# A change to a kernel

A Trainium2 kernel in raw Bass. Each change is traced through the code before it is run; then its result is given, and at the end why.

## The kernel

This version passes the check below. Parts that the changes do not touch are left out, as marked.

~~~python
import concourse.bass as bass
from concourse import mybir
from contextlib import ExitStack
F32, I32, BF16 = mybir.dt.float32, mybir.dt.int32, mybir.dt.bfloat16
ALU = mybir.AluOpType
ACT = mybir.ActivationFunctionType
AX = mybir.AxisListType
N, F, E = 12500, 128, 200000
H, HD, KINDS, EC = 4, 32, 3, 64
NP, NW, WB = 128, 98, 7
NWIN = NW // WB
NPAIR = NWIN // 2
NPAD = NP * NW
N_TAIL = N - NP * (NW - 1)
TE = 128
FULL, REM = E // TE, E % TE
HB = 16
NPASS = -(-(FULL + 1) // (2 * HB))
# ... lines 19 to 28 left out
RW = F + 2 * H
TW = F + H + KINDS * H
# ... lines 31 to 35 left out
BUCKETS, DUMMY, TENS, PACK = 100, 98, 10, 8
GROUP_TILES = 4
GROUP = GROUP_TILES * TE
NGROUP = NT * TE // GROUP + BUCKETS + 4
SUM_W = F + 2
# ... lines 41 to 43 left out
        self.sem, self.base = sem, 0
    def at(self, n):
        return self.base + n
    def close(self, n):
        self.base += n
# ... lines 49 to 59 left out
def build(nc, a, out, ctx):
    def sb(name, shape, dt=F32, at=ctx):
        return at.enter_context(nc.sbuf_tensor(name, shape, dt))
# ... lines 63 to 102 left out
    stored = [count(f"stored{s}") for s in range(2)]
    tab_stored = [count(f"tab_stored{s}") for s in range(2)]
    gathered = [count(f"gathered{s}") for s in range(4)]
    idx_ready = [count(f"idx_ready{s}") for s in range(4)]
    onehot_ready = [count(f"onehot_ready{s}") for s in range(2)]
    sums_ready = [count(f"sums_ready{s}") for s in range(2)]
    evacuated = [count(f"evacuated{s}") for s in range(2)]
    scattered = [count(f"scattered{k}") for k in range(SLOTS)]
    window_in = [count(f"window_in{s}") for s in range(2)]
    nodes_in = [count(f"nodes_in{k}") for k in range(NWIN)]
# ... lines 113 to 117 left out
    pause = count("pause")
    setup_dma = count("setup_dma")
# ... lines 120 to 192 left out
        def _(dve):
            nc.vector.memset(edge_i[:, 0, CHT:NCH, :], int(PAD_DST))
            nc.vector.memset(edge_i[:, 1, CHT:NCH, :], 0)
        @block.sync
        def _(sp):
            for t, s in loads:
                full = t[:, :] if len(t.shape) == 2 else t[:, :, :]
                sp.dma_start(full, s, allow_slow_non_contiguous=True).then_inc(setup_dma.sem, 16)
            setup_dma.close(16 * len(loads))
            sp.wait_ge(setup_dma.sem, setup_dma.at(0))
    with nc.Block() as block:
        @block.gpsimd
        def _(pool):
            for k in range(SLOTS):
                pool.dma_start(primed[4 + k:5 + k, :], zeros[0:1, 0:1]).then_inc(scattered[k].sem, 16)
            for k in scattered:
                k.close(16)
                pool.wait_ge(k.sem, k.at(0))
# ... lines 211 to 226 left out
        def _(act):
            act.wait_ge(c["dve_setup"].sem, c["dve_setup"].at(2))
            nc.scalar.activation(bn1_scale[:, :], bn1_shift[:, :], ACT.Sqrt)
            nc.scalar.activation(bn2_scale[:, :], bn2_shift[:, :], ACT.Sqrt).then_inc(c["act_setup"].sem, 1)
# ... lines 231 to 287 left out
        def _(pe):
            pe.wait_ge(c["dve_setup"].sem, c["dve_setup"].at(1))
            for k in range(NCH):
                for j, s in enumerate((edge_f[:, 0, k, :], edge_f[:, 1, k, :], ranks[:, k, :])):
                    n = 3 * k + j
                    if n >= 8:
                        pe.wait_ge(c["x_turned_out"].sem, c["x_turned_out"].at(n - 7))
                    nc.tensor.transpose(bank(n % 8)[:, 0:128], s, ident[:, :]).then_inc(c["pe_setup"].sem, 1)
        @block.sync
        def _(sp):
            sp.wait_ge(c["dve_setup"].sem, c["dve_setup"].at(2))
            sp.dma_start(keys.rearrange("(c p) k -> p c k", p=128), key_out[:, :, :]).then_inc(setup_dma.sem, 16)
            sp.dma_start(starts_d.rearrange("(c p) k -> p c k", p=128), marks[:, :, :]).then_inc(setup_dma.sem, 16)
            setup_dma.close(32)
            sp.wait_ge(setup_dma.sem, setup_dma.at(0))
# ... lines 303 to 358 left out
        def _(pe):
            pe.wait_ge(c["pool_setup"].sem, c["pool_setup"].at(1))
            for k in range(2):
                for q in range(4):
                    nc.tensor.matmul(bank(4 * k + q)[:, 0:WIDE], pick[:, k, :], dst_T[:, q * WIDE:(q + 1) * WIDE],
                                     start=True, stop=True).then_inc(c["pe_setup"].sem, 1)
            for q in range(4):
                pe.wait_ge(c["x_turned_out"].sem, c["x_turned_out"].at(q + 1))
                nc.tensor.matmul(bank(4 + q)[:, 0:WIDE], pick[:, 1, :], rank_T[:, q * WIDE:(q + 1) * WIDE],
                                 start=True, stop=True).then_inc(c["normed_turned"].sem, 1)
# ... lines 369 to 420 left out
    before = sb("before", [NP, NP], at=work)
# ... lines 422 to 430 left out
    with nc.Block() as block:
# ... lines 432 to 454 left out
        def _(act):
            with act.Fori(0, NPAIR) as i:
                for s in range(2):
                    for j in range(DVE_WINDOWS, WB):
                        w = bass.ds((2 * i + s) * WB + j, 1)
                        ins = nc.scalar.activation(bank(4, 4)[0:NP, 0:NT], first_bc[0:NP, :], ACT.Sign, bias=node_half[:, w],
                                                   scale=-1.0, accum_out=tiles_at[:, w]).then_inc(act_chain.sem, 1)
                        act.wait_ge(act_chain.sem, act_chain.at((2 * i + s) * (WB - DVE_WINDOWS) + j - DVE_WINDOWS + 1))
                    act.sem_inc(half_searched.sem, 1)
        @block.vector
        def _(dve):
# ... lines 466 to 508 left out
            def compare(i, s):
                n = 2 * i + s
                histogram(n)
                dve.wait_ge(gathered[s].sem, gathered[s].at(16 * WB * (i + 1)))
# ... lines 513 to 582 left out
        def _(sp):
            for n, k in enumerate((*stored, *tab_stored)):
                sp.dma_start(primed[n:n + 1, :], zeros[0:1, 0:1]).then_inc(k.sem, 16)
                k.close(16)
                sp.wait_ge(k.sem, k.at(0))
            sp.wait_ge(setup_dma.sem, setup_dma.at(0))
    with nc.Block() as block:
        @block.scalar
        def _(act):
            nc.scalar.activation(dinv[:, :], dinv[:, :], ACT.Sqrt)
# ... lines 593 to 610 left out
    def load_nodes(eng, tile, t, k, sem):
        if whole(t, k):
            eng.dma_start(tile, node_rows(t, k)).then_inc(sem, 16)
        else:
            first = k * WB * NP
            eng.dma_start(tile[:, 0:WB - 1, :], t[first:first + (WB - 1) * NP, :].rearrange("(w p) f -> p w f", p=NP)
                          ).then_inc(sem, 16)
            eng.dma_start(tile[0:N_TAIL, WB - 1, :], t[N - N_TAIL:N, :]).then_inc(sem, 16)
    def store_nodes(eng, t, k, tile, sem):
        if whole(t, k):
            eng.dma_start(node_rows(t, k), tile).then_inc(sem, 16)
        else:
            first = k * WB * NP
            eng.dma_start(t[first:first + (WB - 1) * NP, :].rearrange("(w p) f -> p w f", p=NP), tile[:, 0:WB - 1, :]
                          ).then_inc(sem, 16)
            eng.dma_start(t[N - N_TAIL:N, :], tile[0:N_TAIL, WB - 1, :]).then_inc(sem, 16)
    def moves(t, k):
        return 1 if whole(t, k) else 2
    def rows(t):
# ... lines 630 to 634 left out
    def node_table(kind, x_in, tab_in, tab_out):
        buf = ExitStack()
# ... lines 637 to 689 left out
            def _(dve):
                if messages:
                    nc.vector.memset(rows_in[:, NW - 1, :], 0.0).then_inc(c["dve_setup"].sem, 1)
        with nc.Block() as block:
            @block.sync
            def _(sp):
                if messages:
                    sp.wait_ge(c["dve_setup"].sem, c["dve_setup"].at(1))
                for k in range(NWIN):
                    load_nodes(sp, rows_in[:, columns(k), :], source, k, nodes_in[k].sem)
                if messages:
                    sp.wait_ge(c["gate_ready"].sem, c["gate_ready"].at(1))
                    for first in range(0, BUCKETS, 20):
                        _, at = nc.values_load_multi_w_load_instructions(
                            last_rows_i[0:1, first:first + 20], engines=(mybir.EngineType.SP,), min_val=0,
                            max_val=(NGROUP - 1) * GROUP)
# ... lines 706 to 732 left out
            def _(pe):
                def turn(k):
                    if messages:
                        pe.wait_ge(nodes_in[k].sem, nodes_in[k].at(16 * moves(source, k)))
# ... lines 737 to 796 left out
            def _(dve):
                def scaled(k):
                    dve.wait_ge(rows_in_sem[k].sem, rows_in_sem[k].at(16 * WB))
                    dve.wait_ge(nodes_in[k].sem, nodes_in[k].at(16 * moves(source, k)))
# ... lines 801 to 808 left out
                for k in range(NWIN):
# ... lines 810 to 815 left out
                    else:
# ... lines 817 to 820 left out
                        dve.sem_inc(c["table_out"].sem, 1)
# ... lines 822 to 836 left out
    def node_layer(kind, x_in, x_out, tab_in, tab_out, sums_in=None):
        buf = ExitStack()
# ... lines 839 to 868 left out
            def _(dve):
                if not whole(x_in, NWIN - 1):
                    nc.vector.memset(xb[:, NW - 1, :], 0.0).then_inc(c["dve_setup"].sem, 1)
        with nc.Block() as block:
            @block.sync
            def _(sp):
                def load_own(k):
                    load_nodes(sp, own[:, k % 2, :, :], tab_in, k, window_in[k % 2].sem)
                if not whole(x_in, NWIN - 1):
                    sp.wait_ge(c["dve_setup"].sem, c["dve_setup"].at(1))
                for k in range(NWIN):
                    load_nodes(sp, xb[:, columns(k), :], x_in, k, nodes_in[k].sem)
                    if k < 2 and has_own:
                        load_own(k)
                for k in range(NWIN):
# ... lines 884 to 890 left out
                    store_nodes(sp, x_out, k, nx[:, k % 2, :, :], stored[k % 2].sem)
# ... lines 892 to 894 left out
                for s in range(2):
                    sp.wait_ge(stored[s].sem, stored[s].at(16 * (NPAIR + s * (moves(x_out, NWIN - 1) - 1))))
                    if has_table:
                        sp.wait_ge(tab_stored[s].sem, tab_stored[s].at(16 * NPAIR))
            if has_agg:
                @block.gpsimd
                def _(pool):
                    for w in range(NW):
                        nc.gpsimd.indirect_dma_start(agg[:, w, :], None, run_rows,
                                                     bass.IndirectOffsetOnAxis(ap=node_row[:, w:w + 1], axis=0)
                                                     ).then_inc(rows_in_sem[w // WB].sem, 16)
                    if kind == "L2b":
                        for w in range(NW):
                            if w % WB == 0:
                                pool.wait_ge(c["table_out"].sem, c["table_out"].at(w // WB + 1))
                            nc.gpsimd.indirect_dma_start(kd_edge, bass.IndirectOffsetOnAxis(ap=spot[:, w:w + 1], axis=0),
                                                         kd_node[:, w, :], None).then_inc(gathered[2].sem, 16)
                        pool.wait_ge(gathered[2].sem, gathered[2].at(16 * NW))
            @block.tensor
            def _(pe):
                def update(k):
                    if kind == "L0":
                        pe.wait_ge(nodes_in[k].sem, nodes_in[k].at(16 * moves(x_in, k)))
# ... lines 918 to 967 left out
            def _(act):
# ... lines 969 to 985 left out
                for k in range(NWIN):
# ... lines 987 to 995 left out
                    act.wait_ge(stored[k % 2].sem, stored[k % 2].at(16 * (k // 2)))
# ... lines 997 to 1004 left out
            def _(dve):
                def update(k):
# ... lines 1007 to 1010 left out
                    if has_agg:
                        dve.wait_ge(nodes_in[k].sem, nodes_in[k].at(16 * moves(x_in, k)))
# ... lines 1013 to 1021 left out
                    if kind == "L1":
                        ch.link(nc.vector.tensor_tensor(now, by_window(degree, k), rows(m["nb2_rows"]), ALU.mult))
                        nc.vector.scalar_tensor_tensor(now, xk, 2.0, now, ALU.mult, ALU.add).then_inc(c["batch_done"].sem, 1)
                    if kind == "L2b":
                        dve.wait_ge(window_in[k % 2].sem, window_in[k % 2].at(16 * (k // 2 + 1)))
                        ch.link(nc.vector.tensor_tensor(now, agg_of(k), own[:, k % 2, :, :], ALU.add))
                        dve.sem_inc(c["agg_scaled"].sem, 1)
                        ch.link(nc.vector.tensor_tensor(now, now, by_window(dinv, k), ALU.mult))
                        ch.link(nc.vector.tensor_tensor(now, now, rows(m["gcn_b2_rows"]), ALU.add))
                        nc.vector.tensor_tensor(now, now, xk, ALU.add).then_inc(c["product_out"].sem, 1)
                    if kind == "L3":
# ... lines 1033 to 1036 left out
                        nc.vector.tensor_tensor(now, xk, rows(m["bout_rows"]), ALU.add).then_inc(c["batch_done"].sem, 1)
# ... lines 1038 to 1048 left out
                def add_product(k):
                    now = res_of(k)
                    dve.wait_ge(c["product"].sem, c["product"].at(k + 1))
                    if kind == "L0":
                        ins = nc.vector.tensor_tensor(now, pM, rows(m["b2_rows"]), ALU.add)
# ... lines 1054 to 1058 left out
                def norm(k):
                    ch = Chain(dve, norm_chain, per_norm, k)
                    now = res_of(k)
                    if kind in ("L0", "L2b"):
                        dve.wait_ge(c["activated"].sem, c["activated"].at(k + 1))
                        if kind == "L0":
                            dve.wait_ge(nodes_in[k].sem, nodes_in[k].at(16 * moves(x_in, k)))
# ... lines 1066 to 1080 left out
                def table(k):
# ... lines 1082 to 1084 left out
                    if kind == "L0":
                        ins = nc.vector.tensor_tensor(tk, pV, rows(m["nb1_rows"]), ALU.add)
# ... lines 1087 to 1105 left out
        for k in range(NWIN):
            nodes_in[k].close(16 * moves(x_in, k))
# ... lines 1108 to 1111 left out
        if kind == "L2b":
            gathered[2].close(16 * NW)
        for s in range(2):
            if has_own:
                window_in[s].close(16 * NPAIR)
            stored[s].close(16 * (NPAIR + s * (moves(x_out, NWIN - 1) - 1)))
            tab_stored[s].close(16 * NPAIR * has_table)
        ran = ["variance", "deviation", "scaled", "normed"]
        ran += {"L0": ["x_turned", "x_turned_out", "agg_scaled", "activated", "exponent"], "L1": ["batch_done"],
                "L2b": ["activated", "agg_scaled"], "L3": ["batch_done", "exponent", "exponent_out", "agg_scaled"]}[kind]
        ran += ["agg_turned", "agg_turned_out", "product"] * has_product + ["product_out"]
        ran += ["normed_turned", "normed_turned_out", "table_product", "table_out"] * has_table
        for k in ran:
            c[k].close(n)
        update_chain.close(per_update * n)
        norm_chain.close(per_norm * n)
    GT, GROUPS = 4, NT // 4
    UT = 8
    def wait(eng, semaphore, n):
        if not isinstance(n, int) or n > 0:
            eng.wait_ge(semaphore.sem, semaphore.at(n))
    run_view = runs.rearrange("(r t) f -> r t f", t=NT)
    def halves(i, s):
        return bass.ds((2 * i + s) * HB, HB)
    def edge_pass(name, tab_in):
        buf = ExitStack()
        got = sb(name + "_got", [TE, 4, UT, F], at=buf)
        onehot = sb(name + "_onehot", [TE, 4, UT, TE], at=buf)
        sums = sb(name + "_sums", [TE, 2, HB, F], at=buf)
# ... lines 1141 to 1160 stand in the diff
                    n = 4 * i + v
                    wait(dve, sums_ready[0], 2 * n - 6)
                    dve.sem_inc(pause.sem, 1)
                    tiles = bass.ds(n * UT, UT)
                    nc.vector.tensor_copy(idx4[:, v, :], src_T[:, tiles]).then_inc(idx_ready[v].sem, 1)
                    nc.vector.tensor_copy(onehot[:, v, :, TE - 1], in_last[:, tiles])
                    nc.vector.tensor_copy(rank4[:, v, :], rank_T[:, tiles]).then_inc(dve_chain.sem, 1)
                    dve.wait_ge(dve_chain.sem, dve_chain.at(n + 1))
                    nc.vector.tensor_tensor(onehot[:, v, :, 0:TE - 1],
                                            numbers[:, 0:TE - 1].unsqueeze(1).to_broadcast([TE, UT, TE - 1]),
                                            rank4[:, v, :].unsqueeze(2).to_broadcast([TE, UT, TE - 1]), ALU.is_equal
                                            ).then_inc(onehot_ready[0].sem, 1)
                for v in range(4):
                    unit(0, v)
                with dve.Fori(1, NPASS) as i:
                    for v in range(4):
# ... lines 1177 to 1197 stand in the diff
                    for v in range(4):
                        s = v // 2
                        if v % 2 == 0:
                            act.wait_ge(stored[s].sem, stored[s].at(16 * i))
                        for q in range(2):
                            act.wait_ge(sums_ready[0].sem, sums_ready[0].at(2 * (4 * i + v) + q + 1))
# ... lines 1204 to 1220 stand in the diff
        for s in range(2):
            stored[s].close(16 * NPASS)
        dve_chain.close(4 * NPASS)
        buf.close()
    def source_pass(sums_in, from_one):
        buf = ExitStack()
        rows_in = sb("rows_in", [TE, 4, UT, F], at=buf)
        onehot = sb("s_onehot", [TE, 4, UT, TE], BF16, at=buf)
        of_bucket = sb("of_bucket", [TE, 4, UT, BUCKETS], BF16, at=buf)
        up_to = sb("up_to", [TE, TE], BF16, at=buf)
        ones_b = sb("ones_b", [TE, TE], BF16, at=buf)
        ident_b = sb("ident_b", [TE, TE], BF16, at=buf)
        pick_last = sb("pick_last", [TE, TE], at=buf)
        turned_hot = sb("turned_hot", [TE, 2, 4, TE], at=buf)
        to_send = sb("to_send", [TE, 4, UT, AW], at=buf)
        picked = sb("s_picked", [TE, 2, 4, BUCKETS], at=buf)
        pos = sb("pos", [TE, 4, UT], at=buf)
        pos_i = sb("pos_i", [TE, 4, UT], I32, at=buf)
        rank4 = sb("s_rank", [TE, 4, UT], at=buf)
        hi4 = sb("s_hi", [TE, 4, UT], at=buf)
        hot_ready, of_ready = onehot_ready
        cum_ready, cum_read, carry_ready = c["ea_turned"], c["ea_out"], c["hid_ready"]
        rows_ready, rows_out = sums_ready[0], evacuated[0]
        rows_loaded = nodes_in[0:4]
# ... lines 1245 to 1258 left out
            def _(dve):
                nc.vector.tensor_copy(ident_b[:, :], ident[:, :])
        def cum(q):
            return bank(q)[:, 0:4 * BUCKETS].rearrange("p (t b) -> p t b", b=BUCKETS)
        with nc.Block() as block:
            @block.sync
            def _(sp):
                def unit(i, v):
                    n = 4 * i + v
                    wait(sp, rows_ready, 2 * n - 6)
                    sp.sem_inc(pause.sem, 1)
                    _, places = nc.values_load_multi_w_load_instructions(
                        tile_place[0:1, bass.ds(n * UT, UT)], engines=(mybir.EngineType.SP,), min_val=0, max_val=N)
                    for t, at in enumerate(places):
                        sp.dma_start(rows_in[:, v, t, :], by_run[bass.ds(at, TE), :]).then_inc(rows_loaded[v].sem, 16)
                for v in range(4):
                    unit(0, v)
                with sp.Fori(1, NPASS) as i:
                    for v in range(4):
                        unit(i, v)
            @block.vector
            def _(dve):
                PER = 5
                def unit(i, v):
                    n = 4 * i + v
                    ch = Chain(dve, dve_chain, PER, n)
                    tiles = bass.ds(n * UT, UT)
                    nc.vector.tensor_copy(hi4[:, v, :], hi_T[:, tiles])
                    ch.link(nc.vector.tensor_copy(rank4[:, v, :], rank_T[:, tiles]))
# ... lines 1288 to 1292 left out
                    dve.sem_inc(pause.sem, 1)
# ... lines 1294 to 1298 left out
                    dve.sem_inc(pause.sem, 1)
                    for q in range(2):
                        dve.wait_ge(carry_ready.sem, carry_ready.at(2 * n + q + 1))
                        dve.sem_inc(pause.sem, 1)
                        nc.vector.tensor_tensor(picked[:, q, :, :], cum(q), of_bucket[:, v, 4 * q:4 * q + 4, :], ALU.mult
                                                ).then_inc(cum_read.sem, 1)
                    for q in range(2):
                        dve.wait_ge(cum_read.sem, cum_read.at(2 * n + q + 1))
                        dve.sem_inc(pause.sem, 1)
                        ch.link(nc.vector.tensor_reduce(pos[:, v, 4 * q:4 * q + 4], picked[:, q, :, :], AX.X, ALU.add))
                    dve.wait_ge(scattered[v].sem, scattered[v].at(16 * UT * i))
                    dve.sem_inc(pause.sem, 1)
                    ch.link(nc.vector.tensor_copy(to_send[:, v, :, F], lo_T[:, tiles]))
                    ch.link(nc.vector.tensor_copy(pos_i[:, v, :], pos[:, v, :]))
                    dve.sem_inc(idx_ready[v].sem, 1)
                    assert ch.n == PER
                for v in range(4):
                    unit(0, v)
                with dve.Fori(1, NPASS) as i:
                    for v in range(4):
                        unit(i, v)
                dve_chain.close(PER * 4 * NPASS)
            @block.tensor
            def _(pe):
                def unit(i, v):
                    n = 4 * i + v
                    pe.wait_ge(of_ready.sem, of_ready.at(n + 1))
                    pe.sem_inc(pause.sem, 1)
                    for q in range(2):
                        wait(pe, cum_read, 2 * n + q - 1)
                        pe.wait_ge(carry_ready.sem, carry_ready.at(2 * n + q))
                        pe.sem_inc(pause.sem, 1)
# ... lines 1331 to 1337 left out
                    for q in range(2):
                        wait(pe, counts_out, 2 * n + q - 1)
                        pe.sem_inc(pause.sem, 1)
# ... lines 1341 to 1345 left out
                    for q in range(2):
                        pe.wait_ge(counts_out.sem, counts_out.at(2 * n + q + 1))
                        wait(pe, rows_out, 2 * n + q - 1)
                        pe.sem_inc(pause.sem, 1)
# ... lines 1350 to 1353 left out
                for v in range(4):
                    unit(0, v)
                with pe.Fori(1, NPASS) as i:
                    for v in range(4):
                        unit(i, v)
            @block.scalar
            def _(act):
                def unit(i, v):
# ... lines 1362 to 1375 left out
                for v in range(4):
                    unit(0, v)
                with act.Fori(1, NPASS) as i:
                    for v in range(4):
                        unit(i, v)
            @block.gpsimd
            def _(pool):
# ... lines 1383 to 1385 left out
                with pool.Fori(0, NPASS) as i:
                    for v in range(4):
                        pool.wait_ge(idx_ready[v].sem, idx_ready[v].at(i + 1))
                        pool.wait_ge(rows_out.sem, rows_out.at(2 * (4 * i + v) + 2))
                        pool.sem_inc(pause.sem, 1)
                        for t in range(UT):
                            nc.gpsimd.indirect_dma_start(by_source, bass.IndirectOffsetOnAxis(ap=pos_i[:, v, t:t + 1], axis=0),
# ... lines 1393 to 1395 left out
        for v in range(4):
            scattered[v].close(16 * UT * NPASS)
            rows_loaded[v].close(16 * UT * NPASS)
            idx_ready[v].close(NPASS)
# ... lines 1400 to 1404 left out
    def source_sums(sums_in, from_one):
        buf = ExitStack()
# ... lines 1407 to 1413 left out
        hot_ready, sum_ready, sum_read = onehot_ready[0], sums_ready[0], evacuated[0]
        rows_loaded = nodes_in[0:RINGS]
# ... lines 1416 to 1420 left out
            def _(dve):
                nc.vector.tensor_copy(numbers, from_one[:, :])
        with nc.Block() as block:
            @block.sync
            def _(sp):
                def unit(i, v):
                    n = RINGS * i + v
                    wait(sp, sum_ready, n - RINGS + 1)
                    sp.dma_start(rows_in[:, v, :, :], group_rows[:, bass.ds(n * GU, GU), :]).then_inc(rows_loaded[v].sem, 16)
                for v in range(RINGS):
                    unit(0, v)
                with sp.Fori(1, LAPS) as i:
                    for v in range(RINGS):
                        unit(i, v)
            @block.vector
            def _(dve):
                def compare(i, v):
# ... lines 1438 to 1440 left out
                    dve.sem_inc(pause.sem, 1)
# ... lines 1442 to 1447 left out
                with dve.Fori(1, LAPS) as i:
# ... lines 1449 to 1451 left out
            def _(act):
                def unit(i, v):
                    n = RINGS * i + v
                    act.wait_ge(sum_ready.sem, sum_ready.at(n + 1))
                    wait(act, added, GU * (n - 1))
                    nc.scalar.activation(part[:, v % 2, :, :].rearrange("p (b g) f -> p b (g f)", g=2),
                                         bank(2 * (v % 2), 2).rearrange("p (b f) -> p b f", b=2)[:, :, 0:2 * SUM_W], ACT.Copy
                                         ).then_inc(sum_read.sem, 1)
# ... lines 1460 to 1465 left out
            def _(pool):
                def add(n, parity):
                    _, at = nc.values_load_multi_w_load_instructions(
                        sum_at[0:1, bass.ds(n * GU, GU)], engines=(mybir.EngineType.Pool,), min_val=0,
                        max_val=(BUCKETS - 1) * SUM_W)
                    pool.wait_ge(sum_read.sem, sum_read.at(n + 1))
                    pool.sem_inc(pause.sem, 1)
                    for g in range(GU):
# ... lines 1474 to 1476 left out
                        pool.sem_inc(pause.sem, 1)
# ... lines 1478 to 1481 left out
            def _(pe):
                def unit(i, v):
# ... lines 1484 to 1486 left out
                    pe.sem_inc(pause.sem, 1)
# ... lines 1488 to 1504 left out
    def border_pass(name):
        buf = ExitStack()
# ... lines 1507 to 1513 left out
        with nc.Block() as block:
            @block.sync
            def _(sp):
                sp.dma_start(lasts[:, :, :], last_rows).then_inc(window_in[0].sem, 16)
                sp.dma_start(firsts[:, :, :], first_rows).then_inc(loaded[0].sem, 16)
                sp.wait_ge(c["residual"].sem, c["residual"].at(1))
                sp.dma_start(first_rows, firsts[:, :, :]).then_inc(stored[0].sem, 16)
                sp.wait_ge(stored[0].sem, stored[0].at(16))
            @block.tensor
            def _(pe):
                pe.wait_ge(window_in[0].sem, window_in[0].at(16))
                for k in range(BC):
                    ins = nc.tensor.transpose(bank(k // 4)[:, (k % 4) * BP:(k % 4 + 1) * BP], lasts[:, k, :], ident[0:BP, 0:BP])
                ins.then_inc(c["x_turned"].sem, 1)
                pe.wait_ge(c["normed"].sem, c["normed"].at(1))
                for k in range(BC):
                    ins = nc.tensor.transpose(bank(4 + k // 4)[0:BP, (k % 4) * F:(k % 4 + 1) * F],
                                              carried[:, k * BP:(k + 1) * BP], ident[:, :])
                ins.then_inc(c["normed_turned"].sem, 1)
# ... lines 1533 to 1556 left out
    def message_pass(tab_in):
        buf = ExitStack()
# ... lines 1559 to 1568 left out
            def _(dve):
                nc.vector.memset(time_f[:, CHT:NCH, :], 0.0)
        with nc.Block() as block:
            @block.sync
            def _(sp):
# ... lines 1574 to 1579 left out
                sp.dma_start(time_parts.rearrange("k (c p e) -> p k c e", p=128, e=TE)[:, 0, :, :], time_b[:, 0, :, :]).then_inc(stored[0].sem, 16)
                sp.dma_start(time_parts.rearrange("k (c p e) -> p k c e", p=128, e=TE)[:, 1, :, :], time_b[:, 1, :, :]).then_inc(stored[0].sem, 16)
                sp.dma_start(time_parts.rearrange("k (c p e) -> p k c e", p=128, e=TE)[:, 2, :, :], time_b[:, 2, :, :]).then_inc(stored[0].sem, 16)
                sp.dma_start(wt_parts.rearrange("k f -> (k f)").unsqueeze(0), wt_b[:, :, :].rearrange("p k f -> p (k f)")).then_inc(stored[0].sem, 16)
                sp.wait_ge(stored[0].sem, stored[0].at(64))
# ... lines 1585 to 1604 left out
        got = sb("m_got", [TE, 4, UT, F], at=buf)
        onehot = sb("m_onehot", [TE, 8, GT, TE], at=buf)
        sums = sb("m_sums", [TE, 8, GT, F], at=buf)
# ... lines 1608 to 1613 left out
        idx4 = sb("idx4", [TE, 4, UT], I32, at=buf)
# ... lines 1615 to 1633 left out
        with nc.Block() as block:
            @block.gpsimd
            def _(pool):
                with pool.Fori(0, NPASS) as i:
                    for v in range(4):
                        pool.wait_ge(idx_ready[v].sem, idx_ready[v].at(i + 1))
                        pool.sem_inc(pause.sem, 1)
                        for t in range(UT):
                            nc.gpsimd.indirect_dma_start(got[:, v, t, :], None, tab_in, bass.IndirectOffsetOnAxis(
                                ap=idx4[:, v, t:t + 1], axis=0)).then_inc(gathered[v].sem, 16)
            @block.tensor
            def _(pe):
                def step(i, u):
                    if there(i, u, 4):
# ... lines 1648 to 1650 left out
                        wait(pe, evacuated[0], g - 1)
# ... lines 1652 to 1654 left out
                        ins.then_inc(sums_ready[0].sem, 1)
# ... lines 1656 to 1675 left out
                    if there(i, u, 0):
                        g, r = group(i, u, 0)
                        s = r // 4
                        if r % 4 == 0:
                            pe.wait_ge(loaded[s].sem, loaded[s].at(32 * (i + 1)))
                            if isinstance(i, int) and i == LAST and s == 1:
                                pe.wait_ge(setup_dma.sem, setup_dma.at(16))
                        wait(pe, c["ea_out"], g)
                        pe.sem_inc(pause.sem, 1)
# ... lines 1685 to 1692 left out
            def _(act):
                def step(i, u):
                    if there(i, u, 4):
                        g, r = group(i, u, 4)
                        if r % 4 == 0:
                            s = r // 4
                            act.wait_ge(stored[s].sem, stored[s].at(16 * ((i if u >= 4 else i - 1))))
                        wait(act, sums_ready[0], g + 1)
                        nc.scalar.activation(sums[:, r, :, :].rearrange("p t f -> p (t f)"), bank(5 + r % 2), ACT.Copy
                                             ).then_inc(evacuated[0].sem, 1)
# ... lines 1703 to 1721 left out
            def _(dve):
                def numbers(i, v, unit):
                    wait(dve, sums_ready[0], 2 * unit - 6)
                    dve.sem_inc(pause.sem, 1)
                    nc.vector.tensor_copy(idx4[:, v, :], src_T[:, bass.ds(unit * UT, UT)]).then_inc(idx_ready[v].sem, 1)
                def step(i, u):
                    if u % 2 == 0 and there(i, u, 0):
                        unit = 4 * i + u // 2
                        if not (isinstance(unit, int) and unit + 1 >= 4 * NPASS):
                            numbers(i, (u // 2 + 1) % 4, unit + 1)
                    if u % 2 == 0 and there(i, u, 2):
                        unit = 4 * i + (u - 2) // 2
                        wait(dve, onehot_ready[0], 2 * unit - 6)
                        dve.sem_inc(pause.sem, 1)
# ... lines 1736 to 1738 left out
                        dve.wait_ge(dve_chain.sem, dve_chain.at(unit + 1))
                    if there(i, u, 3):
                        g, r = group(i, u, 3)
                        if r % 2 == 0:
                            dve.wait_ge(gathered[r // 2].sem, gathered[r // 2].at(16 * UT * ((i + 1) if u >= 3 else i)))
# ... lines 1744 to 1746 left out
                    if there(i, u, 2):
# ... lines 1748 to 1753 left out
                        wait(dve, sums_ready[0], g - 7)
# ... lines 1755 to 1767 left out
            def _(sp):
                def load(i, s):
                    h = 2 * i + s
                    wait(sp, c["gate_ready"], 4 * h - 4)
                    if isinstance(h, int) and h == 2 * NPASS - 1:
# ... lines 1773 to 1775 left out
                        sp.dma_start(ea[0:REM, s, whole, :], attr[FULL * TE:E, :]).then_inc(setup_dma.sem, 16)
# ... lines 1777 to 1781 left out
                def store(i, s):
                    h = 2 * i + s
                    sp.wait_ge(evacuated[0].sem, evacuated[0].at(4 * (h + 1)))
                    sp.dma_start(run_view[:, bass.ds(h * HB, HB), :], sums[:, 4 * s:4 * s + 4, :, :].rearrange("p g t f -> p (g t) f")
                                 ).then_inc(stored[s].sem, 16)
# ... lines 1787 to 1801 left out
                for s in range(2):
                    sp.wait_ge(stored[s].sem, stored[s].at(16 * NPASS))
# ... lines 1804 to 1819 left out
    def attention_setup():
        kd_T = sb("kd_T", [TE, H, NT], at=att)
        kind_T = sb("kind_T", [TE, KINDS, NT], at=att)
        buf = ExitStack()
# ... lines 1824 to 1831 left out
        with nc.Block() as block:
            @block.vector
            def _(dve):
                nc.vector.memset(type_i[:, CHT:NCH, :], 0).then_inc(c["dve_setup"].sem, 1)
                ch = Chain(dve, dve_chain)
                dve.wait_ge(loaded[0].sem, loaded[0].at(16))
                ch.link(nc.vector.tensor_scalar(key_in[:, :], key_in[:, :], float(N - 1), None, ALU.min))
                nc.vector.tensor_copy(first_i[:, :], key_in[:, :])
                dve_chain.close(ch.n)
            @block.sync
            def _(sp):
                sp.dma_start(key_in[:, :].unsqueeze(2), keys.rearrange("(c p) k -> p c k", p=128)[:, :, 0:1],
                             allow_slow_non_contiguous=True).then_inc(loaded[0].sem, 16)
                sp.dma_start(keep[:, :, :], starts_d.rearrange("(c p) k -> p c k", p=128)).then_inc(setup_dma.sem, 16)
                sp.dma_start(kd_rows.rearrange("(w p) h -> p w h", p=NP), kd_node[:, :, :]).then_inc(setup_dma.sem, 16)
# ... lines 1847 to 1849 left out
                sp.dma_start(type_i[:, 0:CHT, :], v[0:whole].rearrange("(c p e) -> p c e", c=CHT, p=128)).then_inc(setup_dma.sem, 16)
                sp.dma_start(type_i[0:CHR, CHT, :], v[whole:whole + rest].rearrange("(p e) -> p e", e=TE)).then_inc(setup_dma.sem, 16)
                sp.dma_start(type_i[CHR:CHR + 1, CHT, 0:REM], v[FULL * TE:E].rearrange("(p e) -> p e", p=1)).then_inc(setup_dma.sem, 16)
                setup_dma.close(80)
                sp.wait_ge(setup_dma.sem, setup_dma.at(0))
        c["dve_setup"].close(1)
        loaded[0].close(16)
        with nc.Block() as block:
            @block.gpsimd
            def _(pool):
                for k in range(NCH):
                    nc.gpsimd.indirect_dma_start(first_kd[:, k, :], None, kd_rows, bass.IndirectOffsetOnAxis(
                        ap=first_i[:, k:k + 1], axis=0)).then_inc(gathered[0].sem, 16)
                pool.wait_ge(gathered[0].sem, gathered[0].at(16 * NCH))
            @block.vector
            def _(dve):
                ch = Chain(dve, dve_chain)
                ch.link(nc.vector.tensor_copy(type_f[:, :, :], type_i[:, :, :]))
                nc.vector.tensor_scalar(keep[:, :, :], keep[:, :, :], 1.0 / FAR, 1.0, ALU.mult, ALU.add
                                        ).then_inc(c["dve_setup"].sem, 1)
                dve_chain.close(ch.n)
            @block.sync
            def _(sp):
                sp.dma_start(natural[:, :, :, :], kd_edge[0:NCH * TE * TE, :].rearrange("(c p e) h -> p c e h", p=128, e=TE)
                             ).then_inc(loaded[0].sem, 16)
                sp.wait_ge(loaded[0].sem, loaded[0].at(16))
# ... lines 1876 to 1900 left out
            def _(pe):
                for k in range(NCH):
                    s = k % 2
                    pe.wait_ge(c["normed"].sem, c["normed"].at(k + 1))
                    wait(pe, c["x_turned_out"], k - 1)
                    for h in range(H):
                        nc.tensor.transpose(bank(2 * s)[:, h * TE:(h + 1) * TE], held_kd[:, s, h, :], ident[:, :])
                    nc.tensor.transpose(bank(2 * s + 1)[:, 0:TE], type_f[:, k, :], ident[:, :]).then_inc(c["x_turned"].sem, 1)
# ... lines 1909 to 1912 left out
    def attention_pass(kd_T, kind_T):
        buf = ExitStack()
        HT = H * HB
        got = sb("a_got", [TE, 3, HB, TW], at=buf)
# ... lines 1917 to 1919 left out
        sums = sb("a_sums", [TE, 2, HB, RW], at=buf)
# ... lines 1921 to 1932 left out
        TRIPS = 2 * NPASS // 6
# ... lines 1934 to 1939 left out
        with nc.Block() as block:
            @block.gpsimd
            def _(pool):
                def half(n, u, lap3, lap2):
                    g = u % 3
                    pool.wait_ge(idx_ready[g].sem, idx_ready[g].at(lap3 + 1))
                    pool.sem_inc(pause.sem, 1)
                    for t in range(HB):
                        nc.gpsimd.indirect_dma_start(got[:, g, t, :], None, table3, bass.IndirectOffsetOnAxis(
                            ap=idx3[:, g, t:t + 1], axis=0)).then_inc(gathered[g].sem, 16)
                drive(pool, half)
            @block.vector
            def _(dve):
# ... lines 1953 to 1957 left out
                def half(n, u, lap3, lap2):
                    s, g = u % 2, u % 3
                    tiles = bass.ds(n * HB, HB)
# ... lines 1961 to 2077 left out
        buf = ExitStack()
# ... lines 2079 to 2103 left out
            def _(pool):
                ch = Chain(pool, pool_chain)
                ch.link(nc.gpsimd.memset(head_of[:, :], 1.0))
                ch.link(nc.gpsimd.affine_select(out=head_of[:, :], in_=head_of[:, :], compare_op=ALU.is_ge, fill=0.0, base=0,
                                                pattern=[[1, F]], channel_multiplier=-HD))
                ch.link(nc.gpsimd.affine_select(out=head_of[:, :], in_=head_of[:, :], compare_op=ALU.is_gt, fill=0.0, base=HD,
                                                pattern=[[-1, F]], channel_multiplier=HD))
                pool_chain.close(ch.n)
            @block.sync
            def _(sp):
                sp.dma_start(lasts[:, :, :], last_rows).then_inc(window_in[0].sem, 16)
                sp.wait_ge(window_in[0].sem, window_in[0].at(16))
                sp.dma_start(firsts[:, :, :], first_rows).then_inc(loaded[0].sem, 16)
                sp.wait_ge(loaded[0].sem, loaded[0].at(16))
# ... lines 2118 to 2122 left out
                def _(pe):
                    for first_bank, wide, f0, _ in pieces:
                        for k in range(BC):
                            ins = nc.tensor.transpose(bank(first_bank + k // 4)[0:wide, (k % 4) * BP:(k % 4 + 1) * BP],
                                                      lasts[:, k, f0:f0 + wide], ident[0:BP, 0:BP])
                        ins.then_inc(c["x_turned"].sem, 1)
                @block.vector
                def _(dve):
                    for n, (first_bank, wide, f0, dest) in enumerate(pieces):
                        dve.wait_ge(c["x_turned"].sem, c["x_turned"].at(n + 1))
                        nc.vector.memset(dest[:, 0:1], 0.0)
                        for k in range(4):
                            w = min(4 * BP, NT - k * 4 * BP)
                            nc.vector.tensor_copy(dest[:, 1 + k * 4 * BP:1 + k * 4 * BP + w], bank(first_bank + k)[0:wide, 0:w])
# ... lines 2137 to 2169 left out
            def _(act):
                act.wait_ge(c["exponent"].sem, c["exponent"].at(1))
                nc.scalar.activation(alpha[:, :], alpha[:, :], ACT.Exp)
                nc.scalar.activation(beta[:, :], beta[:, :], ACT.Exp).then_inc(c["exponent_out"].sem, 1)
            @block.tensor
            def _(pe):
                pe.wait_ge(c["normed"].sem, c["normed"].at(1))
                for k, s_ in enumerate((alpha, beta)):
                    for q in range(4):
                        nc.tensor.matmul(bank(4 * k + q)[:, 0:WIDE], head_of[:, :], s_[:, q * WIDE:(q + 1) * WIDE],
                                         start=True, stop=True).then_inc(c["product"].sem, 1)
# ... lines 2181 to 2184 left out
            def _(pe):
                for k in range(BC):
                    nc.tensor.transpose(bank(k // 4)[0:BP, (k % 4) * F:(k % 4 + 1) * F], carried[:, k * BP:(k + 1) * BP], ident[:, :])
                    nc.tensor.transpose(bank(4)[0:BP, k * H:(k + 1) * H], carried_d[:, k * BP:(k + 1) * BP], ident[0:H, 0:H])
                    ins = nc.tensor.transpose(bank(5)[0:BP, k * H:(k + 1) * H], carried_m[:, 1 + k * BP:1 + (k + 1) * BP], ident[0:H, 0:H])
                ins.then_inc(c["x_turned"].sem, 1)
# ... lines 2191 to 2215 left out
            def _(act):
                act.wait_ge(c["exponent"].sem, c["exponent"].at(1))
                nc.scalar.activation(own_f[:, :, :], own_f[:, :, :], ACT.Exp)
                nc.scalar.activation(carry_f[:, :, :], carry_f[:, :, :], ACT.Exp).then_inc(c["exponent_out"].sem, 1)
            @block.sync
            def _(sp):
                sp.wait_ge(c["residual"].sem, c["residual"].at(1))
                sp.dma_start(first_rows, firsts[:, :, :]).then_inc(stored[0].sem, 16)
                sp.wait_ge(stored[0].sem, stored[0].at(16))
# ... lines 2225 to 2266 left out
~~~

## The check

Each version is built for the chip and then run in the instruction-level simulator with its race detector on. The run must end, and the outputs must be finite and agree with the reference within bounds. A version can fail by a data race, a semaphore race, a deadlock, NaN or inf, wrong values, a read of memory that it has not written, or a refusal by the build. The simulator fills memory that was never written with NaN and refuses most reads of bytes that still belong to an earlier tile.

## Change 1, to the kernel above

~~~diff
--- before.py
+++ after.py
@@ -1141,20 +1141,38 @@
         idx4 = sb(name + "_idx", [TE, 4, UT], I32, at=buf)
         rank4 = sb(name + "_rank", [TE, 4, UT], at=buf)
         numbers = bank(7)[:, 0:TE]
+        TRIPS, PART = NPASS // 2, TE // 8
+        by_row = sb(name + "_by_row", [TE, 2, F], at=buf)
+        row_src = sb(name + "_row_src", [1, TRIPS, TE], I32, at=buf)
+        row_in = nodes_in[4:12]
         with nc.Block() as block:
             @block.vector
             def _(dve):
                 nc.vector.tensor_copy(numbers, iota_run[:, :])
+            @block.sync
+            def _(sp):
+                for j in range(TRIPS):
+                    first = (4 * (2 * j + 2) + 3) * UT * TE
+                    sp.dma_start(row_src[0:1, j, :], a["src"][first:first + TE].rearrange("(o e) -> o e", o=1)
+                                 ).then_inc(setup_dma.sem, 16)
+                setup_dma.close(16 * TRIPS)
+                sp.wait_ge(setup_dma.sem, setup_dma.at(0))
         with nc.Block() as block:
             @block.gpsimd
             def _(pool):
-                with pool.Fori(0, NPASS) as i:
+                def unit(i, v, first=0):
+                    pool.wait_ge(idx_ready[v].sem, idx_ready[v].at(i + 1))
+                    pool.sem_inc(pause.sem, 1)
+                    for t in range(first, UT):
+                        nc.gpsimd.indirect_dma_start(got[:, v, t, :], None, tab_in, bass.IndirectOffsetOnAxis(
+                            ap=idx4[:, v, t:t + 1], axis=0)).then_inc(gathered[v].sem, 16)
+                for v in range(4):
+                    unit(0, v)
+                with pool.Fori(0, TRIPS) as j:
                     for v in range(4):
-                        pool.wait_ge(idx_ready[v].sem, idx_ready[v].at(i + 1))
-                        pool.sem_inc(pause.sem, 1)
-                        for t in range(UT):
-                            nc.gpsimd.indirect_dma_start(got[:, v, t, :], None, tab_in, bass.IndirectOffsetOnAxis(
-                                ap=idx4[:, v, t:t + 1], axis=0)).then_inc(gathered[v].sem, 16)
+                        unit(2 * j + 1, v)
+                    for v in range(4):
+                        unit(2 * j + 2, v, int(v == 3))
             @block.vector
             def _(dve):
                 def unit(i, v):
@@ -1177,21 +1195,29 @@
                         unit(i, v)
             @block.tensor
             def _(pe):
-                def unit(i, v):
+                def unit(i, v, rows, fewer, slot=None):
                     n = 4 * i + v
                     pe.wait_ge(onehot_ready[0].sem, onehot_ready[0].at(n + 1))
-                    pe.wait_ge(gathered[v].sem, gathered[v].at(16 * UT * (i + 1)))
+                    pe.wait_ge(gathered[v].sem, gathered[v].at(16 * (UT * (i + 1) - fewer)))
+                    if rows is not None:
+                        for q in range(8):
+                            pe.wait_ge(row_in[q].sem, row_in[q].at(16 * PART * (rows + 1)))
                     wait(pe, evacuated[0], 2 * n - 2)
                     for t in range(UT):
+                        tile = by_row[:, slot, :] if rows is not None and t == 0 else got[:, v, t, :]
                         ins = nc.tensor.matmul(bank(2 * (v % 2) + t // 4)[:, (t % 4) * F:(t % 4 + 1) * F], onehot[:, v, t, :],
-                                               got[:, v, t, :], start=True, stop=True)
+                                               tile, start=True, stop=True)
                         if t % 4 == 3:
                             ins.then_inc(sums_ready[0].sem, 1)
                 for v in range(4):
-                    unit(0, v)
-                with pe.Fori(1, NPASS) as i:
-                    for v in range(4):
-                        unit(i, v)
+                    unit(0, v, None, 0)
+                with pe.Fori(0, TRIPS // 2) as j:
+                    for h in range(2):
+                        r = 2 * j + h
+                        for v in range(4):
+                            unit(2 * r + 1, v, None, r if v == 3 else 0)
+                        for v in range(4):
+                            unit(2 * r + 2, v, r if v == 3 else None, r + 1 if v == 3 else 0, h)
             @block.scalar
             def _(act):
                 with act.Fori(0, NPASS) as i:
@@ -1204,17 +1230,33 @@
                             first = (v % 2) * UT + 4 * q
                             nc.scalar.activation(sums[:, s, first:first + 4, :].rearrange("p t f -> p (t f)"),
                                                  bank(2 * (v % 2) + q), ACT.Copy).then_inc(evacuated[0].sem, 1)
+                        if v % 2:
+                            act.wait_ge(evacuated[0].sem, evacuated[0].at(4 * (2 * i + s + 1)))
+                            act.dma_start(run_view[:, halves(i, s), :], sums[:, s, :, :]).then_inc(stored[s].sem, 16)
+                for s in range(2):
+                    act.wait_ge(stored[s].sem, stored[s].at(16 * NPASS))
             @block.sync
             def _(sp):
-                with sp.Fori(0, NPASS) as i:
-                    for s in range(2):
-                        sp.wait_ge(evacuated[0].sem, evacuated[0].at(4 * (2 * i + s + 1)))
-                        sp.dma_start(run_view[:, halves(i, s), :], sums[:, s, :, :]).then_inc(stored[s].sem, 16)
-                for s in range(2):
-                    sp.wait_ge(stored[s].sem, stored[s].at(16 * NPASS))
+                def tile(j, slot):
+                    for q in range(8):
+                        _, nodes = nc.values_load_multi_w_load_instructions(
+                            row_src[0:1, j, q * PART:(q + 1) * PART].rearrange("o a e -> o (a e)"),
+                            engines=(mybir.EngineType.SP,), min_val=0, max_val=N - 1)
+                        for e, node in enumerate(nodes):
+                            p = q * PART + e
+                            sp.dma_start(by_row[p:p + 1, slot, :], tab_in[bass.ds(node, 1), :]).then_inc(row_in[q].sem, 16)
+                for h in range(2):
+                    tile(slice(h, h + 1), h)
+                with sp.Fori(1, TRIPS // 2) as j:
+                    for h in range(2):
+                        r = 2 * j + h
+                        sp.wait_ge(sums_ready[0].sem, sums_ready[0].at(2 * (4 * (2 * r - 2) + 4)))
+                        tile(bass.ds(r, 1), h)
         for v in range(4):
             idx_ready[v].close(NPASS)
-            gathered[v].close(16 * UT * NPASS)
+            gathered[v].close(16 * (UT * NPASS - (TRIPS if v == 3 else 0)))
+        for q in range(8):
+            row_in[q].close(16 * PART * TRIPS)
         onehot_ready[0].close(4 * NPASS)
         sums_ready[0].close(8 * NPASS)
         evacuated[0].close(8 * NPASS)
~~~

### Trace

1. Hunks in order.
 - Hunk 1 adds `TRIPS, PART`, SBUF `by_row` [128, 2, F] and `row_src` [1, TRIPS, 128] I32, and `row_in = nodes_in[4:12]`. An SP block loads `row_src` from `a["src"]` on `setup_dma`. The Pool loop is re-cut so that unit (2j+2, 3) skips t = 0.
 - Hunk 2 changes the PE unit: a smaller `gathered[3]` count, eight waits on `row_in[q]`, and t = 0 of some units read from `by_row`.
 - Hunk 3 moves the `sums` stores from SP to the scalar queue. SP now fetches single rows of `tab_in` into `by_row` at register-held addresses. The `close` calls follow.

2. Constants. E = 200000, so FULL = 1562 and REM = 64. NPASS = ceil(1563/32) = 49, TRIPS = 24, PART = 16. Units run n = 4i + v from 0 to 195.

3. Does `row_src` stay inside the edges? `first = (4 * (2 * j + 2) + 3) * UT * TE`. For j = 0 the tile is 11 * 8 = 88, edges 11264 to 11391. For j = 23 the tile is 195 * 8 = 1560, edges 199680 to 199807, below 200000. All 128 entries are written before the wait `setup_dma.at(0)`, which follows `close(16 * TRIPS)` and therefore asks for all 24 loads. The count closes. The dtype and shape of `a["src"]`, and the construction of `src_T`, are in left-out lines.

4. Pool trips. Pass 0 runs before the loop. Trip 0 does passes 1 and 2, trip 23 does passes 47 and 48, 49 passes in all. Unit (2j+2, 3) issues t = 1..7, so `gathered[3]` after pass 2r+1 is 16 * (8 * (2r+2) - r), and after pass 2r+2 it is 16 * (8 * (2r+3) - (r+1)). PE passes `fewer` = r and r + 1. For r = 0 these are 256 and 368; for r = 23 the last is 16 * (392 - 24) = 5888, which is also the `close`. The counts agree.

5. Could `gathered[v]` be met by a later unit's gathers? The next gather on slot v waits for `idx_ready[v]`, and DVE raises that after `wait(dve, sums_ready[0], 2 * n - 6)`, that is 2(n-4)+2: unit n-4 has been fully multiplied. So only one unit is in flight per `gathered[v]`, and the same wait protects `got` and `idx4`. Closed.

6. PE trips. Pass 0, then j = 0..11 with h = 0, 1 gives r = 0..23 and passes 1..48. Tile r is read at unit (2r+2, 3) from slot h = r mod 2. SP prologue: `tile(slice(h, h + 1), h)` fills tiles 0 and 1. SP loop j = 1..11 fills r = 2..23 into the same slot parity. Rows and slots match.

7. Can SP overwrite a slot before PE has read it? For tile r it waits for `sums_ready` 2 * (4 * (2r-2) + 4). Tile r-2 is read in unit n = 4(2r-2)+3, after which the count is 2(n+1), the same number. At r = 2 it is 24, reached by unit 11, where tile 0 is read. The write-after-read order of `by_row` closes.

8. Is each PE wait on `row_in` met only by its own tile's rows? The fetch is `sp.dma_start(by_row[p:p+1, slot, :], ...).then_inc(row_in[q].sem, 16)`, with q chosen by partition alone. PE waits `row_in[q].at(16 * PART * (rows + 1))`: 256 for tile 0, 512 for tile 1.
 In the prologue SP issues 16 copies on `row_in[0]` for tile 0, then those for q = 1..7, then 16 more on `row_in[0]` for tile 1. No wait for completion stands between them. Up to 32 copies, worth 512, can thus be in flight on one semaphore while PE waits for 256.
 The value 256 could be made of 15 copies of slot 0 and one of slot 1, or of partial increments of many. Nothing in that wait names slot 0.

9. Does issue on one SP queue order them? The Trainium skill, on DMA, says that completion is not FIFO per issuing engine, and that with two DMAs in flight on one semaphore an intermediate threshold can pass before the earlier data has landed; it prescribes one semaphore per in-flight slot. Here the eight semaphores divide the partitions, while both slots share each of them. The order of issue therefore does not close the question.

10. Does the steady state repair it? At r = 2 SP waits for `sums_ready` 24, after tile 0 is consumed. Tile 1, waited for at 512 in unit (4, 3), may still be in flight when tile 2's copies add to the same `row_in[q]`. A middle trip, r = 12, has the same overlap with tile 11, waited for at 16 * 16 * 12 = 3072. Only the final wait, 6144 for r = 23, has no later copies behind it. So 23 of the 24 tile waits per q can be met by different increments.

11. Contrast with the neighbouring rings. `rows_loaded[v]`, `gathered[v]` and `stored[s]` each belong to one slot, which is refilled only after consumption, as in step 5. `row_in` breaks that property.

12. Stores on the scalar queue. After v = 1 and v = 3, `act.wait_ge(evacuated[0].sem, evacuated[0].at(4 * (2 * i + s + 1)))` covers the eight units' worth of tiles written so far in that half (4 evacuations per half), so the store reads finished `sums`. The engine's own completion is waited for rather than assumed. The next write of half s waits for `stored[s].at(16 * i)`, one store per pass. The final waits are 16 * NPASS. Closed. The removed SP block's waits all reappear here.

13. Legality. Row copies run DRAM to SBUF with matching 128-element fp32 rows, provided `tab_in` has F columns, which its use with `got` implies. The 16-value register loads are smaller than the 20-value ones elsewhere. The matmul's moving operand `by_row[:, slot, :]` is [128, 128] in SBUF with a constant slot. `rearrange("o a e -> o (a e)")` merges a size-1 axis; the builder's treatment is not printed. SBUF grows by 1024 + 12288 = 13312 bytes per partition; the total cannot be formed from the printed lines.

14. Weighing. Indices, gather counts, slot reuse and stores all agree. The one fault is the wait of step 8: increments for both `by_row` slots on one `row_in[q]`, with an intermediate threshold. It exists from tile 0 on, whatever the timing, because both prologue tiles are issued with no completion wait between them. A detector should report it as a wait that different increments can meet. Stale rows read by the matmul would be its consequence on an unlucky schedule and rank behind it. The forecast is a semaphore race.

Verdict before the run: it fails with a semaphore race (chance of passing: 9 in 100).

### Result

The version failed with a semaphore race.

~~~text
SemaphoreRace: PE (I-12842) waits for semaphore $130 nodes_in4 >= 304, which can be met by SP (I-13313) (incremented it to 64), SP (I-13318) (incremented it to 80), SP (I-13323) (incremented it to 96), SP (I-13328) (incremented it to 112), SP (I-13333) (incremented it to 128), SP (I-13338) (incremented it to 144), SP (I-13343) (incremented it to 160), SP (I-13348) (incremented it to 176), SP (I-13353) (incremented it to 192), SP (I-13358) (incremented it to 208), SP (I-13363) (incremented it to 224), SP (I-13368) (incremented it to 240), SP (I-13373) (incremented it to 256), SP (I-13378) (incremented it to 272), SP (I-13383) (incremented it to 288), SP (I-13388) (incremented it to 304) and also by SP (I-13348) (incremented it to 176), SP (I-13353) (incremented it to 192), SP (I-13358) (incremented it to 208), SP (I-13363) (incremented it to 224), SP (I-13368) (incremented it to 240), SP 
~~~

## Why change 1 failed

Another version passed the same check. Against the failing version:

~~~diff
--- before.py
+++ after.py
@@ -1195,13 +1195,13 @@
                         unit(i, v)
             @block.tensor
             def _(pe):
-                def unit(i, v, rows, fewer, slot=None):
+                def unit(i, v, rows, tiles, slot=None):
                     n = 4 * i + v
                     pe.wait_ge(onehot_ready[0].sem, onehot_ready[0].at(n + 1))
-                    pe.wait_ge(gathered[v].sem, gathered[v].at(16 * (UT * (i + 1) - fewer)))
+                    pe.wait_ge(gathered[v].sem, gathered[v].at(16 * tiles))
                     if rows is not None:
-                        for q in range(8):
-                            pe.wait_ge(row_in[q].sem, row_in[q].at(16 * PART * (rows + 1)))
+                        for q in range(4):
+                            pe.wait_ge(row_in[4 * slot + q].sem, row_in[4 * slot + q].at(32 * PART * (rows + 1)))
                     wait(pe, evacuated[0], 2 * n - 2)
                     for t in range(UT):
                         tile = by_row[:, slot, :] if rows is not None and t == 0 else got[:, v, t, :]
@@ -1210,14 +1210,14 @@
                         if t % 4 == 3:
                             ins.then_inc(sums_ready[0].sem, 1)
                 for v in range(4):
-                    unit(0, v, None, 0)
+                    unit(0, v, None, UT)
                 with pe.Fori(0, TRIPS // 2) as j:
                     for h in range(2):
                         r = 2 * j + h
                         for v in range(4):
-                            unit(2 * r + 1, v, None, r if v == 3 else 0)
+                            unit(2 * r + 1, v, None, 15 * r + 2 * UT if v == 3 else 16 * r + 2 * UT)
                         for v in range(4):
-                            unit(2 * r + 2, v, r if v == 3 else None, r + 1 if v == 3 else 0, h)
+                            unit(2 * r + 2, v, j if v == 3 else None, 15 * r + 3 * UT - 1 if v == 3 else 16 * r + 3 * UT, h)
             @block.scalar
             def _(act):
                 with act.Fori(0, NPASS) as i:
@@ -1244,7 +1244,7 @@
                             engines=(mybir.EngineType.SP,), min_val=0, max_val=N - 1)
                         for e, node in enumerate(nodes):
                             p = q * PART + e
-                            sp.dma_start(by_row[p:p + 1, slot, :], tab_in[bass.ds(node, 1), :]).then_inc(row_in[q].sem, 16)
+                            sp.dma_start(by_row[p:p + 1, slot, :], tab_in[bass.ds(node, 1), :]).then_inc(row_in[4 * slot + q // 2].sem, 16)
                 for h in range(2):
                     tile(slice(h, h + 1), h)
                 with sp.Fori(1, TRIPS // 2) as j:
~~~

The message names `nodes_in4`, which is `row_in[0]`. The first increment shown reaches 64, so the base is 48, and 304 is 48 + 16 * PART = 48 + 256: the PE wait for tile 0. SP issues 16 copies per `q` for tile 0 with `.then_inc(row_in[q].sem, 16)`, then the prologue's second `tile` call issues 16 more on the same semaphore with no completion wait between. So 256 can be made of fewer than 16 slot-0 copies plus slot-1 copies. The first list, 64 to 304, is tile 0's 16 copies. The second list is cut off; it likely ends in tile 1's.

The deciding rule: completion is not FIFO per issuing engine, as the DMA skill page says, so a wait that takes an intermediate threshold is ambiguous when another in-flight slot's increments on the same semaphore are ordered neither after the wait nor after the increments it counts; the page's cure is one semaphore per in-flight slot. The message agrees.

The repair increments `row_in[4 * slot + q // 2]` and waits for `32 * PART * (rows + 1)` with `rows` = `j`. Each semaphore now serves one slot; SP refills a slot only after `sums_ready` shows it consumed, so one tile at a time adds to it. This is a cure. The final count is unchanged: 32 * 16 * 12 = 6144.

A chip would be exposed too (not run): PE could multiply rows of `by_row` that have not landed, the stale read the skill page reports for a shared semaphore.

The trace in hindsight. Step 8 decided it: two prologue tiles share `row_in[q]` while PE waits for an intermediate value. Its 256 is relative to the base; the message's 304 is 48 + 256.

Step 12 is false in "the eight units' worth of tiles written so far in that half": a half is two units, 16 tiles, with 4 evacuations. Its conclusion stands.

The numbers 5888 for `gathered[3]` and 24 for the first refill wait recount correctly. Step 11 leans partly on consumers of `rows_loaded` that are left out. The passing run settles, for the simulator, the doubts on the merged `rearrange` and on space, since both remain there.

To carry over. When single-row DMAs fill a double-buffered tile, check that the semaphores are split by slot and not only by partition group: two slots in flight on one semaphore make an intermediate threshold ambiguous when the later slot's increments are ordered neither after the wait nor after the increments it counts.
